# A change to a kernel

A Trainium2 kernel in raw Bass. Each change is traced through the code before it is run; then its result is given, and at the end why.

## The inputs

From the reference program:

~~~python
kernel_name = 'mk_decoder_postln_d1_seqx_r8_ef5c97'
~~~

The reference program's inputs, by name, type and shape:

~~~text
x: float32 [32, 128, 128]
ctx_1024: float32 [32, 77, 128]
L0_attn_in_proj_w: float32 [772, 128]
L0_attn_conv_w: float32 [512, 1, 4]
L0_attn_conv_b: float32 [512]
L0_attn_norm_w: float32 [256]
L0_attn_out_proj_w: float32 [128, 256]
L0_attn_dt_bias: float32 [4]
L0_attn_A_log: float32 [4]
L0_attn_D_param: float32 [4]
L0_xattn_Wq: float32 [128, 128]
L0_xattn_bq: float32 [128]
L0_xattn_Wk: float32 [128, 128]
L0_xattn_bk: float32 [128]
L0_xattn_Wv: float32 [128, 128]
L0_xattn_bv: float32 [128]
L0_ffn_keys: float32 [16, 128]
L0_ffn_w1: float32 [16, 512, 128]
L0_ffn_b1: float32 [16, 512]
L0_ffn_w2: float32 [16, 128, 512]
L0_ffn_b2: float32 [16, 128]
L0_ffn_rw: float32 [16, 128]
L0_ffn_rb: float32 [16]
~~~

## The kernel

This version passes the check below. Parts that the changes do not touch are left out, as marked.

~~~python
from contextlib import ExitStack
import numpy as np
import concourse.bass as bass
from concourse import mybir
F32 = mybir.dt.float32
F32R = mybir.dt.float32r
F16 = mybir.dt.float16
BF16 = mybir.dt.bfloat16
I32 = mybir.dt.int32
U32 = mybir.dt.uint32
ALU = mybir.AluOpType
ACT = mybir.ActivationFunctionType
AX_X = mybir.AxisListType.X
PE, ACTE, SPE = mybir.EngineType.PE, mybir.EngineType.Activation, mybir.EngineType.SP
P = 128
SEQS, L, D = 32, 128, 128
TOKENS = SEQS * L
LC = 77
HEADS, HD = 4, 64
INNER = HEADS * HD
CONV = INNER + 2 * P
TAPS = 4
PLAIN, TAPPED = (0, 1), (2, 3)
E, TOPK, FF = 16, 4, 512
NF = FF // P
EPS = 1e-5
GT = 4
GROUPS = SEQS // GT
GTOK = GT * L
PADT = 132
OFF = TAPS - 1
# ... lines 32 to 43 left out
ROWS_RING, WD_RING, Y_RING, HID_RING = 8, 28, 16, 3
# ... lines 45 to 48 left out
MULTIPLES = TOKENS // P
ROW_W = 130
W_COL, DST_COL = 128, 129
W_SCALE = 64.0
# ... lines 53 to 59 stand in the diff
WORDS = PLANNED // WORD
def decoder_layer(nc, x, xT, ctxT, in_wT, conv_w, conv_wc, conv_b, norm_w, out_wT, dt_bias, a_log, d_param,
                  wq, bq, wk, bk, wv, bv, keysT, w1T, b1T, w2T, b2, rwT, rb, out):
    with ExitStack() as ctx:
# ... lines 64 to 68 left out
        def sem(name):
            if name not in sems:
                sems[name] = ctx.enter_context(nc.semaphore(name))
            return sems[name]
        def wait(eng, name, count):
            if not (isinstance(count, int) and count <= 0):
                eng.wait_ge(sem(name), count)
        def wait_load(eng, name, g, p):
            if p is None:
                wait(eng, name, 16 * g + 16)
            else:
                wait(eng, name, 8 * (g - p) + 16)
# ... lines 81 to 83 left out
        ident = sb("ident", [P, P])
        ident16 = sb("ident16", [P, P], F16)
        causal = sb("causal", [P, P])
        after = sb("after", [P, P], F32R)
# ... lines 88 to 101 left out
        conv_hi = sb("conv_hi", [P, TAPS, CONV], F32R)
        conv_lo = sb("conv_lo", [P, TAPS, CONV], F32R)
        z_hi = sb("z_hi", [P, INNER], F32R)
        z_lo = sb("z_lo", [P, INNER], F32R)
        convb = sb("convb", [P, 4])
        convb_half = sb("convb_half", [P, 4])
        tap_w = sb("tap_w", [P, 4, TAPS])
        tap_half = sb("tap_half", [P, 4, TAPS])
        out_wn = sb("out_wn", [P, 2, D])
        normw = sb("normw", [P, 2])
        dcol = sb("dcol", [P, 2])
        d_diag = sb("d_diag", [P, 2, P])
        dtb = sb("dtb", [P, HEADS])
        alog = sb("alog", [P, HEADS])
        a_exp = sb("a_exp", [P, HEADS])
        wq_s = sb("wq_s", [P, D])
        wk_s = sb("wk_s", [P, D])
        wv_n = sb("wv_n", [P, D])
        bq_s = sb("bq_s", [P, 1])
        bk_s = sb("bk_s", [P, 1])
        bv_n = sb("bv_n", [P, D])
        keys_s = sb("keys_s", [P, E])
        rw_s = sb("rw_s", [P, E])
        rb_s = sb("rb_s", [P, E])
        keys_sq = sb("keys_sq", [P, E])
        route_w = sb("route_w", [P, E])
# ... lines 128 to 137 left out
        b2_16 = sb("b2_16", [P, E, D], F16)
# ... lines 139 to 141 left out
        def take(*shape):
            n = int(np.prod(shape))
            v = arena[:, used["at"]:used["at"] + n]
            used["at"] += n
            assert used["at"] <= ARENA, used["at"]
            if len(shape) == 2:
                v = v.rearrange("p (a b) -> p a b", b=shape[1])
            if len(shape) == 3:
# ... lines 150 to 157 stand in the diff
        after_f = take(P)
        before_f = take(P)
        out_w = take(2, D)
        wv_s = take(D)
        bv_s = take(D)
# ... lines 163 to 167 left out
        z_gate = take(GT, INNER)
        xdt = take(GT, INNER)
        cb_masked = take(GT, L)
        decay = [take(HEADS, L) for _ in range(2)]
        gatedT = take(GT, 2, P)
        res1 = take(GT, D)
        x1_at = used["at"]
        x1 = [take(GT, D) for _ in range(2)]
        junk = take(INNER)
# ... lines 177 to 212 left out
        dta = sb("dta", [P, 3, SEQS * HEADS])
        dta_g = [sb(f"dta_g{p}", [P, 3, GT * HEADS]) for p in range(2)]
        xT_g = [sb(f"xT_g{p}", [P, GT, L]) for p in range(2)]
        x_hi = [sb(f"x_hi{p}", [P, GT, PADT], F32R) for p in range(2)]
        x_lo = [sb(f"x_lo{p}", [P, GT, PADT], F32R) for p in range(2)]
# ... lines 218 to 228 left out
        b2_stage = rows[0][0:1, :, :, :].rearrange("p t k w -> p (t k w)")[:, 0:E * D]
        b2_lo = rows[1][0:1, :, :, :].rearrange("p t k w -> p (t k w)")[:, 0:E * D // 2].bitcast(F16)
# ... lines 231 to 269 left out
        pad_at = sb("pad_at", [1, E], I32)
        banks = [bank(f"bank{n}") for n in range(8)]
        front, segs, mids = banks[0:2], banks[2:4], banks[4:6]
# ... lines 273 to 279 stand in the diff
            ("v", 1), ("z0", 0), ("seg0", 0), ("seg1", 0), ("x1_T", 1), ("ranks", 2), ("early_counts", 3), ("z1", 0), ("q", 1),
            ("cb", 0), ("scores", 1), ("seg2", 0), ("turn_x", 0), ("seg3", 0), ("prob_T", 1), ("y0", 0))
        ACT_ORDER = (
            ("sumsq", 1), ("first_tap2", 0), ("first_tap3", 0), ("gate_T_out", 1), ("norm1", 2),
            ("w2_high", 2), ("split_x", -1), ("x2_T_out", 2), ("silu0", 0), ("row_high", 2), ("silu1", 0),
            ("tap_tanh2", 0), ("norm0", 1), ("tap_tanh3", 0), ("k_out", 1), ("x1_T_out", 1), ("top_exp", 2),
# ... lines 286 to 292 stand in the diff
            ("x_low", -1), ("mix2", 0), ("gate0", 0), ("mix3", 0), ("res2", 1))
        POOL_ORDER = (
            ("norm_b", 2), ("adt0", 0), ("norm_y", 1), ("send2", 3), ("norm_a", 1), ("send3", 3), ("adt1", 0),
            ("send0", 2), ("send1", 2))
        FIRST_LOOPED = 3
        def group_loop(eng, parts_of, order):
            def iteration(g, p):
                for part, lag in order:
                    if isinstance(g, int) and not 0 <= g - lag < GROUPS:
                        continue
                    parts_of[part](g - lag, (p - lag) % 2)
            for g in range(FIRST_LOOPED):
                iteration(g, g % 2)
            with eng.Fori(FIRST_LOOPED // 2, (GROUPS - 1) // 2) as i:
                iteration(2 * i + 1, 1)
                iteration(2 * i + 2, 0)
            iteration(GROUPS - 1, (GROUPS - 1) % 2)
            for g in range(GROUPS, GROUPS + 3):
                iteration(g, g % 2)
# ... lines 312 to 348 left out
        def w_half(layer, e, hl):
            if layer == 0:
                return (w1_hi, w1_lo)[hl][:, bass.ds(e, 1), :, :].rearrange("p e f m -> p (e f) m")
# ... lines 352 to 360 stand in the diff
            at = read_plan(pad_at, first, E // 2, engine, E * REGION - STEP)
            for e in range(E // 2):
                eng.dma_start(rows_dram[bass.ds(at[e], P), :], pad_rows[:, 0, :]).then_inc(sem("padded"), 16)
        @block.sync
# ... lines 365 to 388 stand in the diff
            load(wq_s[:, :], wq)
            load(wk_s[:, :], wk)
# ... lines 391 to 396 stand in the diff
                    wait(sp, "x_lo", g - 1)
                    load(xT_g[p][:, :, :], xT3[:, bass.ds(GT * g, GT), :], f"xT_loaded{p}")
                if isinstance(g, int) and g <= 1:
                    arena_free(sp)
                wait(sp, "res1", GT * (g - 1))
                sp.dma_start(x_tok[p], x[bass.ds(GT * g, GT), :, :].rearrange("s l d -> l s d")
                             ).then_inc(sem(f"x_loaded{p}"), 16)
            def load_ctx(g, p):
                wait(sp, "v_proj", g - 1)
                wait(sp, "k_proj", g - 1)
                sp.dma_start(ctx_s[p][:, :, 0:LC],
                             ctxT[:, bass.ds(GT * g, GT), :]).then_inc(sem(f"ctx_loaded{p}"), 16)
            def load_w(wT, first):
                def run(c, p):
                    for n in range(2):
                        wait(sp, "w_low", 4 * c + first + n - 1)
# ... lines 413 to 422 stand in the diff
            def load_block(j, cols, at):
                r, n = j % ROWS_RING, len(range(STEP)[cols])
                halves = rows_dram[bass.ds(at, n), 0:D].bitcast(F16).rearrange("r (a d) -> r a d", a=2)
                sp.dma_start(xgT[r][:, :, cols], halves, transpose=True).then_inc(sem(f"xg_loaded{r}"), 16)
                sp.dma_start(row_wd[j % WD_RING][:, cols.start // P:cols.stop // P, :],
                             rows_dram[bass.ds(at, n), W_COL:ROW_W].rearrange("(i p) w -> p i w", p=P)
                             ).then_inc(sem(f"xg_loaded{r}"), 16)
            def load_unit(first):
# ... lines 431 to 434 left out
                for j in range(first, first + len(rows_at)):
                    if j == ROWS_RING // 2:
                        sp.wait_ge(sem("w_low"), 2 * E)
                    if j >= ROWS_RING:
                        sp.wait_ge(sem("up"), 2 * (j - ROWS_RING) + 2)
                    if j >= WD_RING:
                        sp.wait_ge(parts_sem(j - WD_RING), parts_landed(j - WD_RING))
                    width = STEP // len(rows_at[j - first])
                    for h, at in enumerate(rows_at[j - first]):
                        load_block(j, slice(h * width, (h + 1) * width), at)
                    m = j + 3
                    if m < STEPS and two_experts(m):
                        for e, place in zip(ex[m - first], staged_at(m)):
                            sp.dma_start(place, w_all[:, bass.ds(e, 1), :].rearrange("p e w -> p (e w)")
# ... lines 449 to 453 left out
            sp.wait_ge(sem("padded"), 16 * E)
            for p in range(2):
                sp.wait_ge(sem(f"rows_sent{p}"), 16 * GT * TOPK * GROUPS // 2 + 16)
            sp.wait_ge(sem("plan"), N_PLAN)
# ... lines 458 to 460 left out
            sp.wait_ge(sem("counts"), 2)
            for p in range(2):
                sp.wait_ge(sem(f"x2_stored{p}"), 16 * (GROUPS // 2))
# ... lines 464 to 466 left out
            for j in range(STEPS - BATCH * BATCH_SEMS, STEPS, BATCH):
                sp.wait_ge(parts_sem(j), parts_landed(j))
            for f in range(GROUPS):
                if f >= PART_BUFS:
                    sp.wait_ge(sem("sum"), 2 * (f - PART_BUFS + 1))
                sp.dma_start(parts[f % PART_BUFS].rearrange("p t k d -> p (t k d)"), parts_v[f, :, :]
                             ).then_inc(sem(f"parts_loaded{f % PART_BUFS}"), 16)
            for p in range(2):
                sp.wait_ge(sem(f"stored{p}"), 16 * (GROUPS // 2))
        @block.gpsimd
        def _(pool):
            pool.memset(ident[:, :], 0.0).then_inc(sem("const0"), 1)
# ... lines 479 to 485 left out
            pool.memset(b2_16[:, :, :], 0.0).then_inc(c, 1)
# ... lines 487 to 491 left out
            for p in range(2):
                pool.memset(x_hi[p][:, :, :].bitcast(F32), 0.0).then_inc(c, 1)
                pool.memset(x_lo[p][:, :, :].bitcast(F32), 0.0).then_inc(c, 1)
# ... lines 495 to 531 left out
            def inv_sqrt(n, src, name_in, count, name_out, done_count):
                wait(pool, name_in, count)
                pool.tensor_tensor(var_e[n][:, :], src, eps4[:, :], ALU.add).then_inc(sem(name_out + "_e"), 1)
# ... lines 535 to 549 left out
            def send_rows(c_, p, t):
# ... lines 551 to 553 left out
                wait(pool, "dst", 2 * c_ + 1)
# ... lines 555 to 561 left out
            group_loop(pool, {"adt0": lambda g, p: spread_adt(g, p, 0),
# ... lines 563 to 565 left out
            def send_parts(j):
                pool.wait_ge(sem("y_scaled"), j + 1)
                gate()
                for h in range(HALVES):
                    dst = row_wd[j % WD_RING][:, h, 1:2].bitcast(U32)
                    pool.indirect_dma_start(parts_dram, bass.IndirectOffsetOnAxis(ap=dst, axis=0),
                                            y_s[j % Y_RING][:, h, :], None, bounds_check=limit, oob_is_err=False
                                            ).then_inc(parts_sem(j), 16)
            for j in range(STEPS):
                send_parts(j)
            for f in range(GROUPS):
# ... lines 577 to 597 stand in the diff
                def run(g, p):
                    if isinstance(g, int) and g == 0 and c == PLAIN[0]:
                        arena_free(act)
                    if c == PLAIN[0]:
                        wait(act, "y", GT * g)
                    wait(act, "conv", len(PLAIN) * g + PLAIN.index(c) + 1)
                    act.activation(xbc[:, c, :], front[c % 2][:, :], ACT.Identity, bias=convb_half[:, c:c + 1])
                    wait(act, "bc", len(TAPPED) * (g - 1) + TAPPED.index(c + 2) + 1)
                    act.activation(th[c % 2], front[c % 2][:, :], ACT.Tanh, bias=convb_half[:, c:c + 1]
                                   ).then_inc(sem("conv_tanh"), 1)
                return run
            def first_tap(c):
                def run(g, p):
                    if isinstance(g, int) and g == 0:
                        arena_free(act)
                    wait(act, "y", GT * g)
                    wait(act, "proj", len(TAPPED) * g + TAPPED.index(c) + 1)
                    act.activation(xbc[:, c, :], segs[c % 2][:, :], ACT.Identity, bias=convb_half[:, c:c + 1],
                                   scale=tap_half[:, c, TAPS - 1:TAPS]).then_inc(sem("first_tap"), 1)
                return run
            def tap_tanh(c):
                def run(g, p):
                    wait(act, f"taps{c}", (TAPS - 1) * (g + 1))
                    wait(act, "xbc", len(PLAIN) * g + PLAIN.index(c - 2) + 1)
                    act.activation(th[c % 2], xbc[:, c, :], ACT.Tanh).then_inc(sem("tap_tanh"), 1)
                return run
            def z_tanh(h):
                def run(g, p):
                    wait(act, "gatedT_ps", 2 * g)
                    wait(act, "sumsq", GT * g)
                    wait(act, "z_proj", 2 * g + h + 1)
# ... lines 629 to 632 left out
            def decays(t):
                def run(g, p):
                    wait(act, "seg", GT * g + t + 1)
                    wait(act, "y", GT * g + t - 1)
                    act.activation(decay[t % 2], segs[t % 2][:, :].rearrange("p (h l) -> p h l", h=HEADS),
                                   ACT.Exp).then_inc(sem("decay"), 1)
# ... lines 639 to 658 left out
            def x1_T(b, p):
                wait(act, "x1T_ps", b + 1)
                wait(act, "q_proj", b)
                act.activation(x1T_s[:, :], late[0][:, :], ACT.Copy).then_inc(sem("x1T"), 1)
# ... lines 663 to 666 left out
            def softmax(b, p):
# ... lines 668 to 670 left out
                for t in range(GT):
                    act.activation(prob[:, t, :], late[0][:, t * LC:(t + 1) * LC], ACT.Exp,
                                   bias=neg_max[:, t:t + 1], accum_out=prob_sum[:, t:t + 1]
                                   ).then_inc(sem("prob"), 1)
            def prob_T(b, p):
                wait(act, "probT_ps", b + 1)
                wait(act, "attended", b)
                act.activation(probT[0:LC, :, :], late[1][0:LC, :].rearrange("p (t l) -> p t l", t=GT),
                               ACT.Copy).then_inc(sem("probT"), 1)
            def x2_T(c, p):
                wait(act, "x2T_ps", c + 1)
# ... lines 682 to 687 stand in the diff
                               ).then_inc(sem("row_high"), 1)
                act.dma_start(x2_dram[bass.ds(c, 1), :, :].rearrange("o p n -> (o p) n"),
                              x2[p][:, :, :].rearrange("p t d -> p (t d)")).then_inc(sem(f"x2_stored{p}"), 16)
# ... lines 691 to 696 left out
            def norm0(g, p):
                wait(act, "x1T_ps", g - 1)
                wait(act, "res2", GT * (g - 1))
                normalise(0, g, res1, x1[p], "x1")
            def norm1(b, p):
                if not isinstance(b, int) or b >= 2:
# ... lines 703 to 706 left out
            def w_high(first):
                def run(c, p):
                    for n in range(2):
                        act.wait_ge(sem(f"w_loaded{n}"), 16 * (2 * c + first // 2 + 1))
                        act.activation(w_half(first, 2 * c + n, 0), w_stage[n][:, :].rearrange(
                            "p (f m) -> p f m", m=P), ACT.Copy, scale=W_SCALE).then_inc(sem("w_high"), 1)
                return run
            def top_exp(c, p):
                wait(act, "top_diff", c + 1)
                wait(act, "row_w", c)
                act.activation(e4[:, :, :], d4[:, :, :], ACT.Exp).then_inc(sem("top_exp"), 1)
# ... lines 718 to 728 left out
            def gelus(j, ex):
                p = j % 2
                wait(act, "hid_low", 2 * (j - 1))
                for f in range(NF):
# ... lines 733 to 741 left out
                    if f == 1:
                        wait(act, "down", j - HID_RING + 1)
                        act.wait_ge(sem("hidden"), NF * j + 2)
                        act.activation(hid16[j % HID_RING][:, 0:2, 0, :], hid[p][:, 0:2, :], ACT.Copy
# ... lines 746 to 753 left out
            def norm_out(f, p):
                act.wait_ge(sem("neg_mean"), f + 1)
                if not isinstance(f, int) or f >= 2:
# ... lines 757 to 766 left out
        @block.vector
        def _(dve):
            v = nc.vector
# ... lines 770 to 800 stand in the diff
            v.tensor_tensor(dt3[:, 0, :, :], dtv, dtb[:, :].unsqueeze(1).to_broadcast([P, SEQS, HEADS]), ALU.add
                            ).then_inc(sem("dt_done"), 1)
# ... lines 803 to 809 stand in the diff
            dve.wait_ge(sem("dt_done"), 4)
            v.scalar_tensor_tensor(dtw[:, 6, :], dtw[:, 5, :], 0.0, dtw[:, 2, :], ALU.is_equal, ALU.mult
                                   ).then_inc(sem("dt_done"), 1)
            v.tensor_scalar(dtw[:, 7, :], dtw[:, 5, :], 1e-30, None, ALU.max).then_inc(sem("dt_done"), 1)
            dve.wait_ge(sem("dt_done"), 6)
            v.reciprocal(dtw[:, 5, :], dtw[:, 7, :]).then_inc(sem("dt_done"), 1)
            dve.wait_ge(sem("dt_done"), 7)
            v.tensor_tensor(dtw[:, 7, :], dtw[:, 5, :], dtw[:, 2, :], ALU.mult).then_inc(sem("dt_done"), 1)
            dve.wait_ge(sem("dt_done"), 8)
            dve.wait_ge(sem("dt_act"), 3)
            v.tensor_tensor(dtw[:, 5, :], dtw[:, 7, :], dtw[:, 4, :], ALU.mult).then_inc(sem("dt_done"), 1)
            dve.wait_ge(sem("dt_done"), 9)
            v.tensor_tensor(dtw[:, 7, :], dtw[:, 5, :], dtw[:, 6, :], ALU.add).then_inc(sem("dt_done"), 1)
            dve.wait_ge(sem("dt_done"), 10)
# ... lines 824 to 830 stand in the diff
            dve.wait_ge(sem("dt_done"), 12)
            v.tensor_copy(dta[:, 1, :].bitcast(F32R), dtw[:, 1, :]).then_inc(sem("dt_done"), 1)
# ... lines 833 to 850 stand in the diff
            def silu(c):
                def run(g, p):
                    wait(dve, "conv_tanh", len(PLAIN) * g + PLAIN.index(c) + 1)
# ... lines 854 to 856 left out
            def taps(c):
                def run(g, p):
                    wait(dve, "first_tap", len(TAPPED) * g + TAPPED.index(c) + 1)
                    out_all = xbc[:, c, :].rearrange("p (t l) -> p t l", t=GT)
                    raw = segs[c % 2][:, :].rearrange("p (t l) -> p t l", t=GT)
                    for n, j in enumerate(range(TAPS - 2, -1, -1)):
                        late_by = TAPS - 1 - j
                        wait(dve, f"taps{c}", (TAPS - 1) * g + n)
                        v.scalar_tensor_tensor(out_all[:, :, late_by:L], raw[:, :, 0:L - late_by],
                                               tap_half[:, c, j:j + 1], out_all[:, :, late_by:L], ALU.mult, ALU.add
                                               ).then_inc(sem(f"taps{c}"), 1)
                return run
            def tapped_silu(c):
                def run(g, p):
                    wait(dve, "tap_tanh", len(TAPPED) * g + TAPPED.index(c) + 1)
# ... lines 872 to 881 left out
            def times_dt(g, p):
# ... lines 883 to 888 left out
                for h in range(2):
                    wait(dve, "x_turned", 2 * g + h + 1)
                    dtc = dta_g[p][:, 0, 2 * HEADS * h:2 * HEADS * (h + 1)]
                    v.tensor_tensor(xdt[:, 2 * h:2 * h + 2, :].rearrange("p t (h n) -> p (t h) n", n=HD),
                                    front[h][:, :].rearrange("p (a n) -> p a n", n=HD),
                                    dtc.unsqueeze(2).to_broadcast([P, 2 * HEADS, HD]), ALU.mult
                                    ).then_inc(sem("xdt"), 1)
            def mask_cb(g, p):
                wait(dve, "cb", g + 1)
                v.tensor_tensor(cb_masked, mids[0][:, :].rearrange("p (t l) -> p t l", t=GT),
                                causal[:, :].unsqueeze(1).to_broadcast([P, GT, L]), ALU.mult
                                ).then_inc(sem("cb_masked"), 1)
            def mix(t):
                def run(g, p):
                    wait(dve, "cb_masked", g + 1)
# ... lines 904 to 934 left out
            def residual1(g, p):
# ... lines 936 to 939 left out
                for t in range(GT):
                    v.scalar_tensor_tensor(res1[:, t, :], mids[1][:, t * D:(t + 1) * D], rstd[2][:, t:t + 1],
                                           x_tok[p][:, t, :], ALU.mult, ALU.add).then_inc(sem("res1"), 1)
# ... lines 943 to 974 left out
            def top_experts(c, p):
# ... lines 976 to 993 left out
                v.tensor_tensor(d4[:, :, :], top8[:, :, 0:TOPK], top8[:, :, 0:1].to_broadcast([P, GT, TOPK]),
                                ALU.subtract).then_inc(sem("top_diff"), 1)
            def chosen(c, p):
                wait(dve, "idx8", c + 1)
                v.tensor_copy(idx_f[:, :, :], idx8[:, :, 0:TOPK]).then_inc(sem("choice"), 1)
                wait(dve, "dst", 2 * c)
                v.tensor_scalar(rows[p][:, :, :, DST_COL].bitcast(U32),
                                dst_of[p][:, :].rearrange("p (t k) -> p t k", k=TOPK), 0.0, None, ALU.add
                                ).then_inc(sem("dst"), 1)
                v.tensor_scalar(dst_of[1 - p][:, :], dst_of[p][:, :], float(GTOK * TOPK), None, ALU.add
                                ).then_inc(sem("dst"), 1)
# ... lines 1005 to 1015 left out
            def weights(c, p):
# ... lines 1017 to 1058 left out
            def early_plan(c, p):
                if not isinstance(c, int) or c != EARLY_GROUPS - 1:
# ... lines 1061 to 1068 left out
                planned(v.tensor_tensor(scratch[:, :, 0:n], cnt[:, :].unsqueeze(2).to_broadcast([1, E, n]),
                                        full.unsqueeze(1).to_broadcast([1, E, n]), ALU.is_gt))
# ... lines 1071 to 1073 left out
                planned(v.tensor_tensor(taken_early[:, 0:E], early_upto[:, 1:E + 1], early_upto[:, 0:E], ALU.subtract))
                planned(v.tensor_scalar(per_early, taken_early[:, 0:E], -float(STEP), float(REGION),
                                        ALU.mult, ALU.add))
                planned(v.tensor_tensor(scratch, early_upto[:, 1:E + 1].unsqueeze(1).to_broadcast([1, EARLY, E]),
                                        step_no[:, 0:EARLY].unsqueeze(2).to_broadcast([1, EARLY, E]), ALU.is_le))
                planned(v.tensor_reduce(step_ef[:, 0:EARLY], scratch, AX_X, ALU.add))
                planned(v.tensor_tensor(scratch, scratch, per_early.unsqueeze(1).to_broadcast([1, EARLY, E]), ALU.mult))
                planned(v.tensor_reduce(row_f[:, 0:EARLY], scratch, AX_X, ALU.add))
                planned(v.scalar_tensor_tensor(row_f[:, 0:EARLY], step_no[:, 0:EARLY], float(STEP),
                                               row_f[:, 0:EARLY], ALU.mult, ALU.add))
# ... lines 1084 to 1090 stand in the diff
                       | {f"xbc{c}": silu(c) for c in PLAIN} | {f"taps{c}": taps(c) for c in TAPPED}
                       | {f"bc{c}": tapped_silu(c) for c in TAPPED} | {f"z_gate{h}": z_gates(h) for h in range(2)}
                       | {f"mix{t}": mix(t) for t in range(GT)} | {f"gate{h}": gates(h) for h in range(2)}, DVE_ORDER)
# ... lines 1094 to 1099 left out
            def plan_blocks():
                planned(v.scalar_tensor_tensor(left, taken_early[:, 0:E], -float(STEP), cnt[:, :], ALU.mult, ALU.add))
                planned(v.tensor_tensor(over, left.unsqueeze(2).to_broadcast([1, E, MULTIPLES]),
                                        multiples[:, :].unsqueeze(1).to_broadcast([1, E, MULTIPLES]), ALU.is_gt))
# ... lines 1104 to 1109 left out
            def plan_taken():
                summed_upto(pairs_upto[:, 1:E + 1], n_pairs, before_e)
                planned(v.tensor_scalar(pairs_upto, pairs_upto, float(LATER), None, ALU.min))
                planned(v.tensor_tensor(n_taken[:, 0:E], pairs_upto[:, 1:E + 1], pairs_upto[:, 0:E], ALU.subtract))
# ... lines 1114 to 1160 left out
            def scaled(j):
# ... lines 1162 to 1202 left out
            def neg_means(f, p):
                dve.wait_ge(sem("mv2"), f + 1)
                dve.wait_ge(sem("rstd2"), f + 1)
                if not isinstance(f, int) or f >= 2:
# ... lines 1207 to 1209 left out
            def summed(f, p):
                sum_parts(f, p)
                if not isinstance(f, int) or f >= 1:
# ... lines 1213 to 1218 left out
        def _(pe):
# ... lines 1220 to 1224 left out
            pe.wait_ge(sem("xT_loaded"), 64)
            pe.wait_ge(sem("in_w_loaded"), 16)
            for n in range(SEQS):
# ... lines 1228 to 1234 stand in the diff
                        wait(pe, "x_hi", g + 1)
                        wait(pe, "x_lo", g + 1)
                    wait(pe, "xdt", 2 * (g - 1) + c % 2 + 1)
                    ps = front[c % 2][:, :]
                    w = slice(c * P, (c + 1) * P)
                    for j in range(TAPS):
                        ins = three(ps, conv_hi[:, j, w], conv_lo[:, j, w], x_hi[p][:, :, j:j + L],
                                    x_lo[p][:, :, j:j + L], start=(j == 0), stop=(j == TAPS - 1))
                    ins.then_inc(sem("conv"), 1)
                return run
            def project(c):
                def run(g, p):
                    wait(pe, "x_hi", g + 1)
                    wait(pe, "x_lo", g + 1)
                    wait(pe, "decay", GT * g - 1 + c % 2)
                    w = slice(c * P, (c + 1) * P)
                    three(segs[c % 2][:, :], conv_hi[:, TAPS - 1, w], conv_lo[:, TAPS - 1, w],
                          x_hi[p][:, :, OFF:OFF + L], x_lo[p][:, :, OFF:OFF + L]).then_inc(sem("proj"), 1)
                return run
            def z_proj(h):
                def run(g, p):
                    wait(pe, "conv_tanh", len(PLAIN) * g + h + 1)
                    for t in (2 * h, 2 * h + 1):
                        ins = three(front[h][:, (t % 2) * INNER:(t % 2 + 1) * INNER],
                                    x_hi[p][:, t, OFF:OFF + L], x_lo[p][:, t, OFF:OFF + L],
                                    z_hi[:, :], z_lo[:, :])
                    ins.then_inc(sem("z_proj"), 1)
                return run
            def turn_x(g, p):
                if isinstance(g, int) and g == 0:
                    pe.wait_ge(sem("keys_sq"), 1)
                    mm(late[1][:, 0:E], ones[:, :], keys_sq[:, :], start=True, stop=True).then_inc(sem("keys_norm"), 1)
                    arena_free(pe)
                wait(pe, "xbc", len(PLAIN) * (g + 1))
# ... lines 1269 to 1276 left out
            def segments(t):
                def run(g, p):
                    wait(pe, "adt", 4 * g + 2 * (t // 2) + 2)
                    wait(pe, "decay", GT * g + t - 1)
                    if t < 2:
                        wait(pe, f"taps{TAPPED[t]}", (TAPS - 1) * (g + 1))
# ... lines 1283 to 1287 left out
            def pair_products(g, p):
                wait(pe, "bc", len(TAPPED) * (g + 1))
# ... lines 1290 to 1294 left out
            def outputs(t):
                def run(g, p):
                    wait(pe, "xdt", 2 * g + t // 2 + 1)
                    if t == 0:
                        wait(pe, "res1", GT * g)
                    if t == 2:
                        wait(pe, "cb_masked", g + 1)
# ... lines 1302 to 1395 left out
            def early_counts(c, p):
                if isinstance(c, int) and c == EARLY_GROUPS - 1:
                    pe.wait_ge(sem("carry"), EARLY_GROUPS)
                    pe.wait_ge(sem("xdt"), 2 * GROUPS)
# ... lines 1400 to 1414 left out
            pe.wait_ge(sem("b2_moved"), 16)
# ... lines 1416 to 1479 left out
def kernel(x, ctx_1024, L0_attn_in_proj_w, L0_attn_conv_w, L0_attn_conv_b, L0_attn_norm_w, L0_attn_out_proj_w,
# ... lines 1481 to 1489 left out
    (xx, cc, inw, cw, cb, nw, ow, dtb, al, dp, wq, bq, wk, bk, wv, bv, keys, w1, b1, w2, b2, rw, rb) = a
    laid = dict(
        x=xx, xT=xx.reshape(TOKENS, D).T, ctxT=cc.transpose(2, 0, 1), in_wT=inw.T,
        conv_w=cw.reshape(CONV, TAPS).T.reshape(-1), conv_wc=cw.reshape(4, P, TAPS).transpose(1, 0, 2), conv_b=cb.reshape(4, P).T, norm_w=nw.reshape(2, P).T,
        out_wT=ow.T.reshape(2, P, D).transpose(1, 0, 2), dt_bias=dtb, a_log=al, d_param=dp,
        wq=wq, bq=bq.reshape(P, 1), wk=wk, bk=bk.reshape(P, 1), wv=wv, bv=bv, keysT=keys.T,
        w1T=w1.transpose(2, 0, 1), b1T=b1.reshape(E, NF, P).transpose(2, 0, 1),
        w2T=w2.reshape(E, D, NF, P).transpose(3, 0, 2, 1).reshape(P, E, NF * D), b2=b2.reshape(1, E * D), rwT=rw.T, rb=rb)
# ... lines 1498 to 1507 left out
~~~

## The check

Each version is built for the chip and then run in the instruction-level simulator with its race detector on. The run must end, and the outputs must be finite and agree with the reference within bounds. A version can fail by a data race, a semaphore race, a deadlock, NaN or inf, wrong values, a read of memory that it has not written, or a refusal by the build. The simulator fills memory that was never written with NaN and refuses most reads of bytes that still belong to an earlier tile.

## Change 1, to the kernel above

~~~diff
--- before.py
+++ after.py
@@ -53,7 +53,8 @@
 SKIP_DST = 1 << 20
 NORM_FACT = float(1.0 / np.sqrt(np.float32(D)))
 N_CONST = 26
-N_WEIGHTS = 20
+N_WEIGHTS = 18
+PLAIN_W = len(PLAIN) * P
 N_SCALED = 9
 EARLY_PLANNED, PADS_PLANNED, N_PLAN = 18, 21, 57
 WORD = 4
@@ -150,8 +151,8 @@
                 v = v.rearrange("p (a b c) -> p a b c", b=shape[1], c=shape[2])
             return v
         in_w = take(CONV + INNER + HEADS)
-        conv_wb = take(TAPS, CONV)
-        conv_f = take(TAPS, CONV)
+        conv_wb = take(TAPS, PLAIN_W)
+        conv_f = take(TAPS, PLAIN_W)
         z_half = take(INNER)
         xT_all = take(SEQS, L)
         dtw = take(8, SEQS * HEADS)
@@ -273,7 +274,7 @@
         late = banks[6:8]
         block = ctx.enter_context(nc.Block())
         LOADS = (
-            ("load_x", -1), ("load_ctx", 0), ("load_w1", 1), ("load_w2", 1))
+            ("load_x", -1), ("load_ctx", 0), ("b2_move", 0), ("load_w1", 1), ("load_w2", 1))
         PE_ORDER = (
             ("y1", 1), ("attended", 2), ("y2", 1), ("y3", 1), ("proj2", 0), ("proj3", 0), ("gate_T0", 1),
             ("gate_T1", 1), ("conv0", 0), ("mixed", 1), ("x2_T", 2), ("conv1", 0), ("logits", 2), ("k", 1),
@@ -286,7 +287,7 @@
             ("z_tanh0", 0), ("z_tanh1", 0), ("q_out", 1), ("decay0", 0), ("decay1", 0), ("softmax", 1),
             ("prob_T_out", 1), ("decay2", 0), ("w1_high", 1), ("decay3", 0))
         DVE_ORDER = (
-            ("gate1", 1), ("dt", 0), ("w1_low", 2), ("shift1", 2), ("taps2", 0), ("taps3", 0), ("w2_low", 2),
+            ("gate1", 1), ("dt", 0), ("b2", 0), ("w1_low", 2), ("shift1", 2), ("taps2", 0), ("taps3", 0), ("w2_low", 2),
             ("res1", 1), ("xbc0", 0), ("top", 2), ("shift0", 1), ("v_out", 1), ("xbc1", 0), ("chosen", 2),
             ("bc2", 0), ("bc3", 0), ("slots", 2), ("weight", 2), ("positions", 2), ("z_gate0", 0),
             ("z_gate1", 0), ("neg_max", 1), ("early_plan", 3), ("cb_masked", 0), ("mix0", 0), ("xdt", 0), ("mix1", 0),
@@ -352,9 +353,8 @@
             return w2_16[:, bass.ds(e, 1), :, hl, :].rearrange("p e f m -> p (e f) m")
         def arena_free(eng):
             eng.wait_ge(sem("dt_proj"), 1)
-            eng.wait_ge(sem("masks_and_mixer"), 4)
+            eng.wait_ge(sem("masks_and_mixer"), 5)
             eng.wait_ge(sem("dt_done"), 14)
-            eng.wait_ge(sem("masks_and_mixer"), 2)
             eng.wait_ge(sem("scaled"), N_SCALED)
         def pad_experts(eng, engine, first):
             eng.wait_ge(sem("plan"), PADS_PLANNED)
@@ -365,24 +365,15 @@
         def _(sp):
             def load(dst, src, name="weights"):
                 sp.dma_start(dst, src).then_inc(sem(name), 16)
+            load(conv_wb, conv_w.rearrange("(j c) -> j c", j=TAPS)[:, 0:PLAIN_W].partition_broadcast(P), "conv_w_loaded")
             for q in range(4):
                 n = SEQS // 4
                 load(xT_all[:, n * q:n * q + n, :],
                      xT[:, n * L * q:n * L * (q + 1)].rearrange("d (s l) -> d s l", l=L), "xT_loaded")
-            load(conv_wb.rearrange("p j c -> p (j c)"), conv_w.partition_broadcast(P), "conv_w_loaded")
             xT3 = xT.rearrange("d (s l) -> d s l", l=L)
-            load(xT_g[0][:, :, :], xT3[:, 0:GT, :], "xT_loaded0")
-            load(dtb[:, :], dt_bias.partition_broadcast(P))
-            load(alog[:, :], a_log.partition_broadcast(P))
             load(convb[:, :], conv_b)
             load(tap_w[:, :, :], conv_wc)
-            load(out_w, out_wT)
             load(normw[:, :], norm_w)
-            for h in range(HEADS):
-                load(dcol[HD * (h % 2):HD * (h % 2) + HD, h // 2:h // 2 + 1],
-                     d_param[h:h + 1].partition_broadcast(HD))
-            load(wv_s, wv)
-            load(bv_s, bv.partition_broadcast(P))
             load(keys_s[:, :], keysT)
             load(rw_s[:, :], rwT)
             load(rb_s[:, :], rb.partition_broadcast(P))
@@ -391,6 +382,9 @@
             load(bq_s[:, :], bq)
             load(bk_s[:, :], bk)
             load(b1_s[:, :, :], b1T)
+            for h in range(HEADS):
+                load(dcol[HD * (h % 2):HD * (h % 2) + HD, h // 2:h // 2 + 1],
+                     d_param[h:h + 1].partition_broadcast(HD))
             load(b2_stage, b2, "b2_loaded")
             def load_x(g, p):
                 if not isinstance(g, int) or g > 0:
@@ -413,10 +407,12 @@
                         load(w_stage[n][:, :], wT[:, bass.ds(2 * c + n, 1), :].rearrange("d e f -> d (e f)"),
                              f"w_loaded{n}")
                 return run
+            def move_b2(g, p):
+                if isinstance(g, int) and g == 1:
+                    sp.wait_ge(sem("b2_split"), 2)
+                    load(b2_16[1:2, :, :].rearrange("p e d -> p (e d)"), b2_lo, "b2_moved")
             load_x(0, 0)
-            sp.wait_ge(sem("b2_split"), 2)
-            load(b2_16[1:2, :, :].rearrange("p e d -> p (e d)"), b2_lo, "b2_moved")
-            group_loop(sp, {"load_x": load_x, "load_w1": load_w(w1T, 0), "load_w2": load_w(w2T, 2), "load_ctx": load_ctx}, LOADS)
+            group_loop(sp, {"b2_move": move_b2, "load_x": load_x, "load_w1": load_w(w1T, 0), "load_w2": load_w(w2T, 2), "load_ctx": load_ctx}, LOADS)
             for p in range(2):
                 sp.wait_ge(sem(f"rows_sent{p}"), 16 * GT * TOPK * EARLY_GROUPS // 2 + 16)
             sp.wait_ge(sem("plan"), EARLY_PLANNED)
@@ -577,21 +573,32 @@
                 inv_sqrt(f % TOTALS, mv[f % TOTALS][:, :, 1], "mv2", f + 1, "rstd2", f + 1)
         @block.scalar
         def _(act):
-            act.dma_start(in_w, in_wT).then_inc(sem("in_w_loaded"), 16)
+            def load(dst, src, name="weights"):
+                act.dma_start(dst, src).then_inc(sem(name), 16)
+            load(in_w, in_wT, "in_w_loaded")
+            load(xT_g[0][:, :, :], xT.rearrange("d (s l) -> d s l", l=L)[:, 0:GT, :], "xT_loaded0")
+            load(dtb[:, :], dt_bias.partition_broadcast(P), "dt_w_loaded")
+            load(alog[:, :], a_log.partition_broadcast(P), "dt_w_loaded")
+            load(out_w, out_wT)
+            load(wv_s, wv)
+            load(bv_s, bv.partition_broadcast(P))
             def split_x(g, p):
                 wait_load(act, f"xT_loaded{p}", g, p)
                 wait(act, "z_proj", 2 * (g - 1))
                 wait(act, "x_lo", g - 1)
                 act.activation(x_hi[p][:, :, OFF:OFF + L], xT_g[p][:, :, :], ACT.Copy).then_inc(sem("x_hi"), 1)
+            act.wait_ge(sem("dt_w_loaded"), 32)
+            act.activation(a_exp[:, :], alog[:, :], ACT.Exp).then_inc(sem("dt_act"), 1)
             act.wait_ge(sem("constants"), N_CONST)
-            act.wait_ge(sem("mixer_w"), 2 + len(TAPPED))
-            act.activation(conv_hi[:, :, :], conv_f, ACT.Copy).then_inc(sem("mixer_high"), 1)
             split_x(0, 0)
             act.wait_ge(sem("mixer_w"), 1)
             act.activation(z_hi[:, :], z_half, ACT.Copy).then_inc(sem("mixer_high"), 1)
+            act.activation(conv_hi[:, TAPS - 1, PLAIN_W:CONV], in_w[:, INNER + PLAIN_W:INNER + CONV], ACT.Copy
+                           ).then_inc(sem("mixer_high"), 1)
+            act.wait_ge(sem("mixer_w"), 2)
+            act.activation(conv_hi[:, :, 0:PLAIN_W], conv_f, ACT.Copy).then_inc(sem("mixer_high"), 1)
             act.wait_ge(sem("dt_done"), 2)
             act.activation(dtw[:, 2, :], dtw[:, 1, :], ACT.Exp).then_inc(sem("dt_act"), 1)
-            act.activation(a_exp[:, :], alog[:, :], ACT.Exp).then_inc(sem("dt_act"), 1)
             act.wait_ge(sem("dt_done"), 3)
             act.activation(dtw[:, 4, :], dtw[:, 3, :], ACT.Ln).then_inc(sem("dt_act"), 1)
             def silu(c):
@@ -682,6 +689,8 @@
                 wait(act, "logits", c)
                 act.activation(x2T_s[:, :], late[0][:, :], ACT.Copy).then_inc(sem("x2T"), 1)
             def row_high(c, p):
+                if isinstance(c, int) and c == 0:
+                    act.wait_ge(sem("b2_moved"), 16)
                 wait(act, "x2", c + 1)
                 act.wait_ge(sem(f"rows_sent{p}"), 8 * GT * TOPK * (c - p) + 16)
                 act.activation(rows[p][:, :, 0, 0:D // 2].bitcast(F16), x2[p][:, :, :], ACT.Copy
@@ -770,31 +779,27 @@
             dve.wait_ge(sem("in_w_loaded"), 16)
             dve.wait_ge(sem("conv_w_loaded"), 16)
             v.tensor_scalar(z_half, in_w[:, 0:INNER], 0.5, None, ALU.mult).then_inc(sem("mixer_w"), 1)
-            v.scalar_tensor_tensor(conv_f, conv_wb, 0.5, in_w[:, INNER:INNER + CONV].unsqueeze(1).to_broadcast(
-                [P, TAPS, CONV]), ALU.mult, ALU.mult).then_inc(sem("mixer_w"), 1)
-            dve.wait_ge(sem("mixer_w"), 2)
-            for c in TAPPED:
-                v.tensor_copy(conv_f[:, TAPS - 1, c * P:(c + 1) * P], in_w[:, INNER + c * P:INNER + (c + 1) * P]
-                              ).then_inc(sem("mixer_w"), 1)
+            v.scalar_tensor_tensor(conv_f, conv_wb, 0.5, in_w[:, INNER:INNER + PLAIN_W].unsqueeze(1).to_broadcast(
+                [P, TAPS, PLAIN_W]), ALU.mult, ALU.mult).then_inc(sem("mixer_w"), 1)
             dve.wait_ge(sem("constants"), N_CONST)
             v.tensor_copy(after[:, :], after_f).then_inc(sem("masks_and_mixer"), 1)
             v.tensor_copy(before16[:, :], before_f).then_inc(sem("masks_and_mixer"), 1)
+            def x_low(g, p):
+                wait(dve, "x_hi", g + 1)
+                wait(dve, "z_proj", 2 * (g - 1))
+                v.tensor_tensor(x_lo[p][:, :, OFF:OFF + L], xT_g[p][:, :, :],
+                                x_hi[p][:, :, OFF:OFF + L].bitcast(F32), ALU.subtract).then_inc(sem("x_lo"), 1)
+            x_low(0, 0)
             dve.wait_ge(sem("mixer_high"), 1)
-            v.tensor_tensor(conv_lo[:, :, :], conv_f, conv_hi[:, :, :].bitcast(F32), ALU.subtract
+            v.tensor_tensor(z_lo[:, :], z_half, z_hi[:, :].bitcast(F32), ALU.subtract).then_inc(sem("masks_and_mixer"), 1)
+            dve.wait_ge(sem("mixer_high"), 2)
+            tapped = slice(PLAIN_W, CONV)
+            v.tensor_tensor(conv_lo[:, TAPS - 1, tapped], in_w[:, INNER + PLAIN_W:INNER + CONV],
+                            conv_hi[:, TAPS - 1, tapped].bitcast(F32), ALU.subtract).then_inc(sem("masks_and_mixer"), 1)
+            dve.wait_ge(sem("mixer_high"), 3)
+            v.tensor_tensor(conv_lo[:, :, 0:PLAIN_W], conv_f, conv_hi[:, :, 0:PLAIN_W].bitcast(F32), ALU.subtract
                             ).then_inc(sem("masks_and_mixer"), 1)
-            dve.wait_ge(sem("mixer_high"), 2)
-            v.tensor_tensor(z_lo[:, :], z_half, z_hi[:, :].bitcast(F32), ALU.subtract).then_inc(sem("masks_and_mixer"), 1)
-            dve.wait_ge(sem("weights"), 16 * N_WEIGHTS)
-            s = sem("scaled")
-            v.tensor_scalar(convb_half[:, :], convb[:, :], 0.5, None, ALU.mult).then_inc(s, 1)
-            v.tensor_scalar(tap_half[:, :, :], tap_w[:, :, :], 0.5, None, ALU.mult).then_inc(s, 1)
-            for c in range(2):
-                v.tensor_scalar(out_wn[:, c, :], out_w[:, c, :], normw[:, c:c + 1], None, ALU.mult).then_inc(s, 1)
-                v.tensor_scalar(d_diag[:, c, :], ident[:, :], dcol[:, c:c + 1], None, ALU.mult).then_inc(s, 1)
-            v.tensor_scalar(wv_n[:, :], wv_s, NORM_FACT, None, ALU.mult).then_inc(s, 1)
-            v.tensor_scalar(bv_n[:, :], bv_s, NORM_FACT, None, ALU.mult).then_inc(s, 1)
-            v.scalar_tensor_tensor(route_w[:, :], keys_s[:, :], 2.0, rw_s[:, :], ALU.mult, ALU.add).then_inc(s, 1)
-            v.tensor_tensor(keys_sq[:, :], keys_s[:, :], keys_s[:, :], ALU.mult).then_inc(sem("keys_sq"), 1)
+            dve.wait_ge(sem("dt_w_loaded"), 32)
             dve.wait_ge(sem("dt_proj"), 1)
             dtv = late[0][:, 0:SEQS * HEADS].rearrange("p (s h) -> p s h", h=HEADS)
             dt3 = dtw.rearrange("p n (s h) -> p n s h", h=HEADS)
@@ -803,7 +808,7 @@
             dve.wait_ge(sem("dt_done"), 1)
             v.scalar_tensor_tensor(dtw[:, 1, :], dtw[:, 0, :], -1.0, dtw[:, 0, :], ALU.mult, ALU.min
                                    ).then_inc(sem("dt_done"), 1)
-            dve.wait_ge(sem("dt_act"), 1)
+            dve.wait_ge(sem("dt_act"), 2)
             v.tensor_scalar(dtw[:, 3, :], dtw[:, 2, :], 1.0, None, ALU.add).then_inc(sem("dt_done"), 1)
             dve.wait_ge(sem("dt_done"), 3)
             v.tensor_scalar(dtw[:, 5, :], dtw[:, 3, :], -1.0, None, ALU.add).then_inc(sem("dt_done"), 1)
@@ -824,7 +829,6 @@
             v.scalar_tensor_tensor(dta[:, 0, :], dtw[:, 0, :], 0.0, dtw[:, 7, :], ALU.max, ALU.add
                                    ).then_inc(sem("dt_done"), 1)
             dve.wait_ge(sem("dt_done"), 11)
-            dve.wait_ge(sem("dt_act"), 2)
             v.scalar_tensor_tensor(dt3[:, 1, :, :], dta[:, 0, :].rearrange("p (s h) -> p s h", h=HEADS), -1.0,
                                    a_exp[:, :].unsqueeze(1).to_broadcast([P, SEQS, HEADS]), ALU.mult, ALU.mult
                                    ).then_inc(sem("dt_done"), 1)
@@ -833,18 +837,28 @@
             dve.wait_ge(sem("dt_done"), 13)
             v.tensor_tensor(dta[:, 2, :].bitcast(F32R), dtw[:, 1, :], dta[:, 1, :], ALU.subtract
                             ).then_inc(sem("dt_done"), 1)
-            dve.wait_ge(sem("b2_loaded"), 16)
-            b2_hi = b2_16[0:1, :, :].rearrange("p e d -> p (e d)")
-            v.tensor_scalar(b2_hi, b2_stage, W_SCALE, None, ALU.mult).then_inc(sem("b2_split"), 1)
-            dve.wait_ge(sem("b2_split"), 1)
-            v.scalar_tensor_tensor(b2_lo, b2_stage, W_SCALE, b2_hi, ALU.mult, ALU.subtract).then_inc(sem("b2_split"), 1)
-            def x_low(g, p):
-                wait(dve, "x_hi", g + 1)
-                wait(dve, "z_proj", 2 * (g - 1))
-                v.tensor_tensor(x_lo[p][:, :, OFF:OFF + L], xT_g[p][:, :, :],
-                                x_hi[p][:, :, OFF:OFF + L].bitcast(F32), ALU.subtract).then_inc(sem("x_lo"), 1)
-            x_low(0, 0)
+            dve.wait_ge(sem("weights"), 16 * N_WEIGHTS)
+            s = sem("scaled")
+            v.tensor_scalar(convb_half[:, :], convb[:, :], 0.5, None, ALU.mult).then_inc(s, 1)
+            v.tensor_scalar(tap_half[:, :, :], tap_w[:, :, :], 0.5, None, ALU.mult).then_inc(s, 1)
+            for c in range(2):
+                v.tensor_scalar(out_wn[:, c, :], out_w[:, c, :], normw[:, c:c + 1], None, ALU.mult).then_inc(s, 1)
+                v.tensor_scalar(d_diag[:, c, :], ident[:, :], dcol[:, c:c + 1], None, ALU.mult).then_inc(s, 1)
+            v.tensor_scalar(wv_n[:, :], wv_s, NORM_FACT, None, ALU.mult).then_inc(s, 1)
+            v.tensor_scalar(bv_n[:, :], bv_s, NORM_FACT, None, ALU.mult).then_inc(s, 1)
+            v.scalar_tensor_tensor(route_w[:, :], keys_s[:, :], 2.0, rw_s[:, :], ALU.mult, ALU.add).then_inc(s, 1)
+            v.tensor_tensor(keys_sq[:, :], keys_s[:, :], keys_s[:, :], ALU.mult).then_inc(sem("keys_sq"), 1)
+            def split_b2(g, p):
+                if not (isinstance(g, int) and g == 1):
+                    return
+                dve.wait_ge(sem("b2_loaded"), 16)
+                b2_hi = b2_16[0:1, :, :].rearrange("p e d -> p (e d)")
+                v.tensor_scalar(b2_hi, b2_stage, W_SCALE, None, ALU.mult).then_inc(sem("b2_split"), 1)
+                dve.wait_ge(sem("b2_split"), 1)
+                v.scalar_tensor_tensor(b2_lo, b2_stage, W_SCALE, b2_hi, ALU.mult, ALU.subtract).then_inc(sem("b2_split"), 1)
             def group_dt(g, p):
+                if isinstance(g, int) and g == 0:
+                    dve.wait_ge(sem("dt_done"), 14)
                 wait(dve, "adt", 4 * (g - 1))
                 v.tensor_copy(dta_g[p][:, :, :], dta[:, :, bass.ds(GT * HEADS * g, GT * HEADS)]
                               ).then_inc(sem("dta_g"), 1)
@@ -1084,7 +1098,7 @@
                 planned(v.tensor_scalar(step_row[:, 0:EARLY], row_f[:, 0:EARLY], float(E * REGION), None, ALU.min))
                 plan_words(0, EARLY // WORD, words[:, 0:EARLY // WORD, :])
                 assert n_plan[0] == EARLY_PLANNED
-            group_loop(dve, {"early_plan": early_plan, "dt": group_dt, "x_low": x_low, "xdt": times_dt, "cb_masked": mask_cb, "res1": residual1,
+            group_loop(dve, {"early_plan": early_plan, "dt": group_dt, "b2": split_b2, "x_low": x_low, "xdt": times_dt, "cb_masked": mask_cb, "res1": residual1,
                              "shift0": shift_of(0), "shift1": shift_of(1), "v_out": v_out, "neg_max": row_max, "res2": residual2,
                              "w1_low": w_low(0), "w2_low": w_low(2), "top": top_experts, "chosen": chosen,
                              "weight": weights, "slots": slots, "positions": positions}
@@ -1228,7 +1242,7 @@
                 ins = mm(late[0][:, HEADS * n:HEADS * (n + 1)], xT_all[:, n, :], in_w[:, INNER + CONV:],
                          start=True, stop=True)
             ins.then_inc(sem("dt_proj"), 1)
-            pe.wait_ge(sem("masks_and_mixer"), 4)
+            pe.wait_ge(sem("masks_and_mixer"), 5)
             def conv(c):
                 def run(g, p):
                     if c == PLAIN[0]:
~~~

### Trace

1. The hunks, in order.
 - Constants: `N_WEIGHTS` 20 to 18, and `PLAIN_W` = 256 is new.
 - Arena: `conv_wb` and `conv_f` go from [4, 512] to [4, 256].
 - Orders: `b2_move` enters `LOADS`, `b2` enters `DVE_ORDER`.
 - `arena_free`: `masks_and_mixer` 4 to 5, the wait for 2 goes.
 - SP: the `conv_wb` load is sliced and first; `xT_g[0]`, `dtb`, `alog`, `out_w`, `wv_s`, `bv_s` leave; `dcol` moves later; the b2 move enters the loop.
 - ACT: takes those six loads, does `a_exp` first, and splits the `conv_hi` copy in two.
 - `row_high`: new wait on `b2_moved`.
 - DVE: `conv_f` halves, `x_low(0, 0)` comes early, `conv_lo` splits, `dt_act` thresholds change, the scaled block follows the dt chain, `split_b2` runs at g == 1, and `group_dt` gains a wait.
 - PE: waits for `masks_and_mixer` 5.

2. Counting `weights`. Before: dtb, alog, convb, tap_w, out_w, normw, four dcol, wv, bv, keys, rw, rb, wq, wk, bq, bk, b1 = 20. `dtb` and `alog` now use `dt_w_loaded`, leaving 18. ACT supplies 3 of them and SP 15. The only printed wait is for 16 * 18 = 288, the full total, so completion order between the two queues cannot satisfy it early. `dt_w_loaded` has two DMAs and both waits ask for 32.

3. Are the narrowed convolution weights enough? `conv(c)` reads all taps for c in 0, 1: columns 0:256. `project(c)` reads only `conv_hi[:, TAPS - 1, w]` and its low part for c in 2, 3: columns 256:512 of tap 3. The new copy fills exactly those from `in_w[:, INNER + PLAIN_W:INNER + CONV]`, 256 columns, unscaled as the removed `tensor_copy` had them. In the weight setup taps 0 to 2 of columns 256:512 stay unwritten, and no printed line reads them. The load slice `[:, 0:PLAIN_W].partition_broadcast(P)` gives [128, 4, 256], the shape of `conv_wb`. The multiply broadcasts 256 columns of `in_w` to [128, 4, 256]. Shapes agree.

4. `mixer_w`: `z_half` gives 1, `conv_f` gives 2, both on VectorE. ACT waits 1 before `z_hi`, then 2 before the plain `conv_hi`. The tapped copy reads `in_w` with no direct wait for `in_w_loaded`. Is that DMA ordered? ACT has met `mixer_w` 1, which VectorE raised on completing an instruction issued after `dve.wait_ge(sem("in_w_loaded"), 16)`. It closes there.

5. `mixer_high`: z 1, tapped 2, plain 3. VectorE waits 1 for `z_lo`, 2 for tapped low, 3 for plain low. Its own read of `conv_f`, whose wait was removed, is covered: `mixer_high` 3 follows ACT's wait on `mixer_w` 2, which needs `conv_f` complete. That matters since the Trainium skill (VectorE page) says the drain does not make a same-engine read-after-write safe. `masks_and_mixer`: after 1, before16 2, z_lo 3, tapped 4, plain 5. PE and `arena_free` wait for 5, which subsumes the removed 2.

6. `dt_act`: `a_exp` 1, `dtw[2]` 2, Ln 3. VectorE reads `dtw[2]` after 2 and the logarithm after 3. `a_exp` is read after `dt_done` 11, later than the wait for 3, so the removed wait is covered. `dtb` is read after `dt_w_loaded` 32, `alog` likewise on ACT.

7. `x_low(0, 0)` early: does it cycle with ACT? ACT waits `dt_w_loaded`, constants, then `xT_loaded0` 16, all from DMA or setup lines. It raises `x_hi` to 1 and does not need `x_lo` for g = 0. VectorE then proceeds to z. No cycle. `xT_g[0]` now arrives on ACT's queue while g = 2 arrives on SP's, on one semaphore. SP's second load waits `x_lo` at 1, which follows `x_hi` 1, which follows the wait for 16, so the two loads are not in flight together.

8. Arena reuse. `out_w`, `wv_s`, `bv_s` are last read by the scaled block, which `arena_free` covers with 9: convb, tap, two out_wn, two d_diag, wv, bv, route. `in_w`'s new ACT reader is covered by `masks_and_mixer` 4 and 5. `dtw` and `xT_all` are covered by 14 and `dt_proj`. The regions shrink by 2048 elements in all, so the first layout cannot overflow from this.

9. `group_dt` at g = 0 waits `dt_done` 14 before reading `dta`, which closes the final subtraction into `dta[:, 2, :]`. ACT's first `convb_half` and `tap_half` reads come after `arena_free(act)` in `first_tap2`. `keys_sq` is awaited by PE.

10. The b2 schedule, iteration 0: both new parts see g = 0 and do nothing. Iteration 1 on VectorE: gate1(0), dt(1), then `split_b2` waits `b2_loaded` and raises `b2_split` to 2. On SP: `load_x(2, 0)` waits `x_lo` 1 and `res1` 4, `load_ctx(1)` has no positive wait, and `b2_move` waits `b2_split` 2. `res1` of group 0 is issued by VectorE in iteration 1 after b2, and needs no SP load from this iteration: x and ctx of group 0 came earlier. `load_w` of c = 0 follows, for ACT's `w1_high` late in iteration 1. No printed cycle. Iteration 2 and the looped part do nothing for b2, as g is not 1 or not an int.

11. `b2_stage` lies in `rows[0]`, `b2_lo` in `rows[1]`, and both now live until iteration 1. Can row writes reach them too soon? ACT's `row_high(0)` is in iteration 2 and waits `b2_moved` 16. VectorE writes `DST_COL` of `rows[0]` in `chosen(0)`, iteration 2, after its own reads of the stage in iteration 1 and behind the wait for `idx8`, which VectorE raises on an instruction issued after those reads. For `rows[1]`, `chosen(1)` is in iteration 3 and does not wait on `b2_moved`. It stands behind the top experts of group 1, hence logits of group 1, hence ACT's `x2_T_out` of c = 1 in iteration 3, issued after `row_high(0)` passed `b2_moved`. ACT's own `row_high(1)` is also later. Those links of top experts and logits are partly in omitted lines, but their dataflow runs that way.

12. An open place: `rows_sent{p}` carries an extra 16 from an omitted line. Were that line to wait for `b2_moved` before Pool's group loop, Pool would never spread adt for group 0, `res1` would stay at 0 and SP would never reach the move. No printed line shows such a wait; the only other printed `b2_moved` wait is PE's, after its loop, where the move is long done.

13. `b2_16[1:2]` was memset by Pool. VectorE has passed `constants` before raising `b2_split`, so SP's DMA follows the memset. Both b2 operations keep partition 0 starts, legal for the engine.

14. Weighing: every changed count matches its increments and every moved read has a writer ahead of it. The riskiest new access is the DMA read of `b2_lo` in `rows[1]` during the loop, closed by `act.wait_ge(sem("b2_moved"), 16)` in `row_high(0)` and what depends on it. The remaining doubt is an unseen early `b2_moved` wait, or a row write that escapes this chain. The expectation is a pass.

Verdict before the run: it passes the check (chance of passing: 82 in 100).

### Result

The version passed the check. It also gave the right result on a Trainium2 chip.

## Why change 1 passed

A near version failed with a data race:

~~~text
RaceCondition: Single-core race (core 0)
READ(dta) without proper synchronization with prior op WRITE(dta) which is DVE instruction #22, but this READ is only synchronized with DVE instructions through #21.
Prior Instruction I-6918 : DVE TensorTensor wait:S[dt_done]>=13 out=[dt.float32r@dta_set+256:[[384, 128], [1, 128]]] in=[dt.float32@arena_set+7300:[[11430, 128], [1, 128]], dt.float32@dta_set+128:[[384, 128], [1, 128]]] op=AluOpType.subtract  update:S[dt_done]++1
Current Instruction I-6930 : DVE TensorCopy out=[dt.float32@dta_g0_set:[[48, 128], [1, 48]]] in=[dt.float32@dta_set:[[384, 128], [128, 3], [1, 16]]]  update:S[dta_g]++1
~~~

From that version to this one:

~~~diff
--- before.py
+++ after.py
@@ -858,4 +858,6 @@
                 v.scalar_tensor_tensor(b2_lo, b2_stage, W_SCALE, b2_hi, ALU.mult, ALU.subtract).then_inc(sem("b2_split"), 1)
             def group_dt(g, p):
+                if isinstance(g, int) and g == 0:
+                    dve.wait_ge(sem("dt_done"), 14)
                 wait(dve, "adt", 4 * (g - 1))
                 v.tensor_copy(dta_g[p][:, :, :], dta[:, :, bass.ds(GT * HEADS * g, GT * HEADS)]
~~~

The easiest place to break is the first read of `dta` in `group_dt`. The last write, `v.tensor_tensor(dta[:, 2, :].bitcast(F32R), ...)`, raises `dt_done` to 14, while VectorE's own last wait on that chain before it is for 13.

Before the change, the b2 split stood between that write and the group loop. Its `dve.wait_ge(sem("b2_split"), 1)` waited on a later VectorE instruction, so the detector could likely count the `dta` write as finished too.

Now `split_b2` runs only at g == 1, behind `dt` in `DVE_ORDER`. The scaled block in its place waits only for `weights`, which DMAs raise.

The near version lacks the added line. Its message names I-6918, which waits for `dt_done` 13 and writes `dta`, and I-6930, the copy into `dta_g0`. The read is synchronized only through #21, and the write is #22. `dve.wait_ge(sem("dt_done"), 14)` at g == 0 supplies that order.

The rule comes from the message, and the Trainium skill's VectorE page agrees: the DRAIN does not make a same-engine read-after-write safe. The page also says that one intervening VectorE operation removed the measured staleness. Ten stand here, so harm from the near version on a chip is doubtful and was not run. This version gave the right result on a chip.

The trace in hindsight. The forecast was right. Step 9 decided it: the wait for `dt_done` 14 "closes the final subtraction into `dta[:, 2, :]`". It gave one sentence to the place where the near version raced and did not note that the moved `b2_split` wait had likely covered it; step 14 ranked `b2_lo` as the riskiest access instead. Recounted: 18 `weights` loads (15 SP, 3 ACT), 9 `scaled` increments, 5 `masks_and_mixer`, 3 `mixer_high`, 3 `dt_act`.



Step 12 rested on a left-out line; the pass settles that no early `b2_moved` wait blocks the kernel. Step 11 rested partly on left-out lines; the simulator reported no race there.

To carry over. When a change moves a block out from between a VectorE write and a VectorE read, check whether a semaphore wait inside that block was what ordered the pair, and whether the read now has its own wait for the last increment.
